# Moving the low-half split of the normalised, transposed activations from GpSimd to VectorE in `norm_split`

A Trainium2 kernel in raw Bass, reviewed for correctness before it was run.

## The reference

~~~python
import numpy as np
import jax
import jax.numpy as jnp
def _softmax(x, axis=-1):
    return jax.nn.softmax(x, axis=axis)
def _gelu(x):
    return jax.nn.gelu(x, approximate=True)
def _silu(x):
    return jax.nn.silu(x)
def _sigmoid(x):
    return jax.nn.sigmoid(x)
def _layernorm(x, axis=-1, eps=1e-05):
    m = jnp.mean(x, axis=axis, keepdims=True)
    v = jnp.var(x, axis=axis, keepdims=True)
    return (x - m) / jnp.sqrt(v + eps)
def _scatter_add(tgt, idx, src, axis=0):
    return tgt.at[idx].add(src)
def _segment_sum(src, seg, n):
    return jax.ops.segment_sum(src, seg, n)
kernel_name = 'mk_macaron_d2_jaxref_r8_a1f1e8'
def setup_inputs(seed: int=0):
    np.random.seed(seed)
    _w = jnp.asarray
    def _L0_attn_setup():
        import jax, jax.numpy as jnp
        import numpy as np
        import math
        NUM_HEADS = 16
        D_MODEL = 128
        B, T = (1, 512)
        key = jax.random.key(seed)
        kx, kq, kk, kv, ko = jax.random.split(key, 5)
        s = 1.0 / math.sqrt(D_MODEL)
        return {'x': jax.random.normal(kx, (B, T, D_MODEL), dtype=jnp.float32), 'Wq': jax.random.normal(kq, (D_MODEL, D_MODEL), dtype=jnp.float32) * s, 'Wk': jax.random.normal(kk, (D_MODEL, D_MODEL), dtype=jnp.float32) * s, 'Wv': jax.random.normal(kv, (D_MODEL, D_MODEL), dtype=jnp.float32) * s, 'Wo': jax.random.normal(ko, (D_MODEL, D_MODEL), dtype=jnp.float32) * s}
    _L0_attn_in = _L0_attn_setup()
    def _L0_ffn_setup():
        import jax, jax.numpy as jnp
        import numpy as np
        NUM_EXPERTS = 4
        key = jax.random.key(seed)
        ks = jax.random.split(key, 8)
        B, L, H = (8, 256, 128)
        F = 4 * H
        s = 0.02
        x = jax.random.normal(ks[0], (B, L, H), dtype=jnp.float32)
        Wr = jax.random.normal(ks[1], (H, NUM_EXPERTS), dtype=jnp.float32) * s
        br = jnp.zeros((NUM_EXPERTS,), dtype=jnp.float32)
        We1 = jax.random.normal(ks[2], (NUM_EXPERTS, H, F), dtype=jnp.float32) * s
        be1 = jnp.zeros((NUM_EXPERTS, F), dtype=jnp.float32)
        We2 = jax.random.normal(ks[3], (NUM_EXPERTS, F, H), dtype=jnp.float32) * s
        be2 = jnp.zeros((NUM_EXPERTS, H), dtype=jnp.float32)
        return {'x': x, 'Wr': Wr, 'br': br, 'We1': We1, 'be1': be1, 'We2': We2, 'be2': be2}
    _L0_ffn_in = _L0_ffn_setup()
    def _L1_attn_setup():
        import jax, jax.numpy as jnp
        import numpy as np
        H = 16
        LN_EPS = 1e-05
        key = jax.random.key(seed)
        ks = jax.random.split(key, 10)
        B, N, D = (2, 256, 128)
        s = 1.0 / np.sqrt(D).astype(np.float32)
        x = jax.random.normal(ks[0], (B, N, D), jnp.float32)
        Wq = jax.random.normal(ks[1], (D, D), jnp.float32) * s
        Wk = jax.random.normal(ks[2], (D, D), jnp.float32) * s
        Wv = jax.random.normal(ks[3], (D, D), jnp.float32) * s
        Wo = jax.random.normal(ks[4], (D, D), jnp.float32) * s
        bq = jnp.zeros((D,), jnp.float32)
        bk = jnp.zeros((D,), jnp.float32)
        bv = jnp.zeros((D,), jnp.float32)
        bo = jnp.zeros((D,), jnp.float32)
        beta = jnp.ones((H,), jnp.float32)
        t = jnp.ones((H,), jnp.float32)
        ln_w = jnp.ones((D,), jnp.float32)
        ln_b = jnp.zeros((D,), jnp.float32)
        return {'x': x, 'Wq': Wq, 'bq': bq, 'Wk': Wk, 'bk': bk, 'Wv': Wv, 'bv': bv, 'Wo': Wo, 'bo': bo, 'beta': beta, 't': t, 'ln_w': ln_w, 'ln_b': ln_b}
    _L1_attn_in = _L1_attn_setup()
    def _L1_ffn_setup():
        import jax, jax.numpy as jnp
        import numpy as np
        B, S, D, M, E, K = (2, 256, 128, 176, 8, 2)
        key = jax.random.key(seed)
        k0, k1, k2, k3, k4 = jax.random.split(key, 5)
        scale = 0.02
        return {'x': jax.random.normal(k0, (B, S, D), dtype=jnp.float32), 'w_gate': jax.random.normal(k1, (D, E), dtype=jnp.float32) * scale, 'w_g': jax.random.normal(k2, (E, D, M), dtype=jnp.float32) * scale, 'w_u': jax.random.normal(k3, (E, D, M), dtype=jnp.float32) * scale, 'w_d': jax.random.normal(k4, (E, M, D), dtype=jnp.float32) * scale}
    _L1_ffn_in = _L1_ffn_setup()
    _d = {'L0_attn_x': _L0_attn_in['x'], 'L0_attn_Wq': _L0_attn_in['Wq'], 'L0_attn_Wk': _L0_attn_in['Wk'], 'L0_attn_Wv': _L0_attn_in['Wv'], 'L0_attn_Wo': _L0_attn_in['Wo'], 'L0_ffn_Wr': _L0_ffn_in['Wr'], 'L0_ffn_br': _L0_ffn_in['br'], 'L0_ffn_We1': _L0_ffn_in['We1'], 'L0_ffn_be1': _L0_ffn_in['be1'], 'L0_ffn_We2': _L0_ffn_in['We2'], 'L0_ffn_be2': _L0_ffn_in['be2'], 'L1_attn_Wq': _L1_attn_in['Wq'], 'L1_attn_bq': _L1_attn_in['bq'], 'L1_attn_Wk': _L1_attn_in['Wk'], 'L1_attn_bk': _L1_attn_in['bk'], 'L1_attn_Wv': _L1_attn_in['Wv'], 'L1_attn_bv': _L1_attn_in['bv'], 'L1_attn_Wo': _L1_attn_in['Wo'], 'L1_attn_bo': _L1_attn_in['bo'], 'L1_attn_beta': _L1_attn_in['beta'], 'L1_attn_t': _L1_attn_in['t'], 'L1_attn_ln_w': _L1_attn_in['ln_w'], 'L1_attn_ln_b': _L1_attn_in['ln_b'], 'L1_ffn_w_gate': _L1_ffn_in['w_gate'], 'L1_ffn_w_g': _L1_ffn_in['w_g'], 'L1_ffn_w_u': _L1_ffn_in['w_u'], 'L1_ffn_w_d': _L1_ffn_in['w_d']}
    _x0 = _d['L0_attn_x']
    _d['L0_attn_x'] = jax.random.normal(jax.random.fold_in(jax.random.key(seed), 1), (4, 1024, 128), dtype=_x0.dtype)
    del _x0
    return _d
def reference(L0_attn_x, L0_attn_Wq, L0_attn_Wk, L0_attn_Wv, L0_attn_Wo, L0_ffn_Wr, L0_ffn_br, L0_ffn_We1, L0_ffn_be1, L0_ffn_We2, L0_ffn_be2, L1_attn_Wq, L1_attn_bq, L1_attn_Wk, L1_attn_bk, L1_attn_Wv, L1_attn_bv, L1_attn_Wo, L1_attn_bo, L1_attn_beta, L1_attn_t, L1_attn_ln_w, L1_attn_ln_b, L1_ffn_w_gate, L1_ffn_w_g, L1_ffn_w_u, L1_ffn_w_d):
    def _L0_attn_ref(x, Wq, Wk, Wv, Wo):
        import jax, jax.numpy as jnp
        import numpy as np
        import math
        NUM_HEADS = 16
        D_MODEL = 128
        B, T = (1, 512)
        Bx, Tx, D = x.shape
        H = NUM_HEADS
        dk = D // H
        q = (x @ Wq.T).reshape(Bx, Tx, H, dk)
        k = (x @ Wk.T).reshape(Bx, Tx, H, dk)
        v = (x @ Wv.T).reshape(Bx, Tx, H, dk)
        scores = jnp.einsum('bthd,bshd->bhts', q, k) / math.sqrt(dk)
        causal_mask = jnp.triu(jnp.ones((Tx, Tx), dtype=bool), k=1)
        scores = jnp.where(causal_mask, jnp.float32(-jnp.inf), scores).astype(jnp.float32)
        attn = jax.nn.softmax(scores, axis=-1)
        out = jnp.einsum('bhts,bshd->bthd', attn, v).reshape(Bx, Tx, D)
        return out @ Wo.T
    def _L0_ffn_ref(x, Wr, br, We1, be1, We2, be2):
        import jax, jax.numpy as jnp
        import numpy as np
        NUM_EXPERTS = 4
        logits = jnp.einsum('blh,he->ble', x, Wr) + br
        top_expert = jnp.argmax(logits, axis=-1)
        mask = jax.nn.one_hot(top_expert, NUM_EXPERTS, dtype=x.dtype)
        out = jnp.zeros_like(x)
        for e in range(NUM_EXPERTS):
            h1 = jax.nn.relu(jnp.einsum('blh,hf->blf', x, We1[e]) + be1[e])
            oe = jnp.einsum('blf,fh->blh', h1, We2[e]) + be2[e]
            out = out + mask[..., e:e + 1] * oe
        return out
    def _L1_attn_ref(x, Wq, bq, Wk, bk, Wv, bv, Wo, bo, beta, t, ln_w, ln_b):
        import jax, jax.numpy as jnp
        import numpy as np
        H = 16
        LN_EPS = 1e-05
        B, N, D = x.shape
        dh = D // H
        def proj(W, b):
            return (x @ W.T + b).reshape(B, N, H, dh).transpose(0, 2, 1, 3)
        Q, K, V = (proj(Wq, bq), proj(Wk, bk), proj(Wv, bv))
        S = jnp.einsum('bhnd,bhmd->bhnm', Q, K) / dh ** 0.5
        W_tau = jax.nn.softmax(S, axis=-1)
        b_ = beta.reshape(1, H, 1, 1)
        t_ = t.reshape(1, H, 1, 1)
        W_sigma = 1.0 / ((1.0 + jnp.abs(S) / b_) ** 2 + t_ ** 2)
        W_sigma = W_sigma / W_sigma.sum(axis=-1, keepdims=True)
        tau = jnp.einsum('bhnm,bhmd->bhnd', W_tau, V).transpose(0, 2, 1, 3).reshape(B, N, D)
        sigma = jnp.einsum('bhnm,bhmd->bhnd', W_sigma, V).transpose(0, 2, 1, 3).reshape(B, N, D)
        f = 0.5 * tau + 0.5 * sigma
        y = f @ Wo.T + bo
        mu = y.mean(axis=-1, keepdims=True)
        var = jnp.mean((y - mu) ** 2, axis=-1, keepdims=True)
        out = x + ln_w * (y - mu) * jax.lax.rsqrt(var + LN_EPS) + ln_b
        return out
    def _L1_ffn_ref(x, w_gate, w_g, w_u, w_d):
        import jax, jax.numpy as jnp
        import numpy as np
        B, S, D, M, E, K = (2, 256, 128, 176, 8, 2)
        scores = x @ w_gate
        topk_scores, topk_idx = jax.lax.top_k(scores, K)
        topk_probs = jax.nn.softmax(topk_scores, axis=-1)
        gating = jnp.sum(jax.nn.one_hot(topk_idx, E, dtype=topk_probs.dtype) * topk_probs[..., None], axis=-2)
        hidden = jax.nn.silu(jnp.einsum('bsd,edm->ebsm', x, w_g)) * jnp.einsum('bsd,edm->ebsm', x, w_u)
        expert_out = jnp.einsum('ebsm,emd->ebsd', hidden, w_d)
        y = jnp.einsum('bse,ebsd->bsd', gating, expert_out)
        return y
    x = L0_attn_x
    x = x + 0.5 * _L0_ffn_ref(_layernorm(x, axis=-1), L0_ffn_Wr, L0_ffn_br, L0_ffn_We1, L0_ffn_be1, L0_ffn_We2, L0_ffn_be2)
    x = x + _L0_attn_ref(_layernorm(x, axis=-1), L0_attn_Wq, L0_attn_Wk, L0_attn_Wv, L0_attn_Wo)
    x = x + 0.5 * _L0_ffn_ref(_layernorm(x, axis=-1), L0_ffn_Wr, L0_ffn_br, L0_ffn_We1, L0_ffn_be1, L0_ffn_We2, L0_ffn_be2)
    x = x + 0.5 * _L1_ffn_ref(_layernorm(x, axis=-1), L1_ffn_w_gate, L1_ffn_w_g, L1_ffn_w_u, L1_ffn_w_d)
    x = x + _L1_attn_ref(_layernorm(x, axis=-1), L1_attn_Wq, L1_attn_bq, L1_attn_Wk, L1_attn_bk, L1_attn_Wv, L1_attn_bv, L1_attn_Wo, L1_attn_bo, L1_attn_beta, L1_attn_t, L1_attn_ln_w, L1_attn_ln_b)
    x = x + 0.5 * _L1_ffn_ref(_layernorm(x, axis=-1), L1_ffn_w_gate, L1_ffn_w_g, L1_ffn_w_u, L1_ffn_w_d)
    return x
_drawn_inputs = setup_inputs
def setup_inputs(seed=0):
    import zlib
    import numpy as np
    out = dict(_drawn_inputs(seed))
    spreads = {'L0_ffn_br': (0.0, 0.1),
     'L0_ffn_be1': (0.0, 0.1),
     'L0_ffn_be2': (0.0, 0.1),
     'L1_attn_bq': (0.0, 0.606),
     'L1_attn_bk': (0.0, 0.8),
     'L1_attn_bv': (0.0, 0.1),
     'L1_attn_bo': (0.0, 0.1),
     'L1_attn_beta': (1.0, 0.6),
     'L1_attn_t': (1.0, 0.6),
     'L1_attn_ln_w': (1.0, 0.2),
     'L1_attn_ln_b': (0.0, 0.1)}
    factors = {'L1_ffn_w_gate': 8.0, 'L1_ffn_w_g': 8.0, 'L1_ffn_w_u': 8.0, 'L1_ffn_w_d': 8.0}
    for name, (base, spread) in spreads.items():
        noise = np.random.default_rng([zlib.crc32(name.encode()), seed]).standard_normal(out[name].shape)
        drawn = base * np.exp(spread * noise) if base else spread * noise
        out[name] = jnp.asarray(drawn.astype(out[name].dtype))
    for name, factor in factors.items():
        out[name] = (out[name] * factor).astype(out[name].dtype)
    return out
~~~

## The kernel before

This version passed the check below.

Parts that the change does not touch are left out, as marked.

~~~python
from contextlib import ExitStack
import numpy as np
import concourse.bass as bass
from concourse import mybir
F32 = mybir.dt.float32
F16 = mybir.dt.float16
BF16 = mybir.dt.bfloat16
I32 = mybir.dt.int32
ALU = mybir.AluOpType
ACT = mybir.ActivationFunctionType
AX = mybir.AxisListType
P = 128
B, T, D = 4, 1024, 128
H, DH = 16, 8
TOK = B * T
NT = TOK // P
TT = T // P
HEADS = B * H
CH = 512
NCH = TOK // CH
LN_EPS = 1e-5
E0, F0 = 4, 512
# ... lines 23 to 25 left out
SPLIT = 3
MAX_PARTS = 2
PROD = SPLIT * SPLIT * DH
ONES_ROW = 96
RING = 4
SIGN_OFF = 0x7FFFFFFF
WSCALE = 64.0
REGION = TOK + P
SLOTS0 = NT + E0 - 1
PADS = E0 + SLOTS0 - NT
ROWS = E0 * REGION + (SLOTS0 - NT) * P
REC = D + 1
FW = 5 * F0 + D
# ... lines 39 to 45 left out
class Mem:
    def __init__(self, nc, ctx, tag):
        self.nc, self.ctx, self.tag, self.sems = nc, ctx, tag, []
    def sb(self, name, shape, dt=F32):
        return self.ctx.enter_context(self.nc.sbuf_tensor(f"{self.tag}_{name}", shape, dt))
    def ps(self, name, shape, dt=F32):
        return self.ctx.enter_context(self.nc.psum_tensor(f"{self.tag}_{name}", shape, dt))
    def sem(self, name):
        self.sems.append(self.ctx.enter_context(self.nc.semaphore(f"{self.tag}_{name}")))
# ... lines 55 to 64 left out
def norm_split(nc, tag, X, XNT, ident, split, router, incoming=None, front=None):
    XH, XL = split
    wr, router_in, router_loads, score = router
    XR, YR = 3, 4
    with ExitStack() as ctx:
# ... lines 70 to 73 left out
        xn = m.sb("xn", [P, XR, 4, D])
        pt = m.ps("pt", [P, 2, CH])
        psr = m.ps("psr", score.shape)
        summed, stats_done, mv_done, ve_ready, ln_var, rs_ready, newton, scaled = (
            m.sem(x) for x in ("summed", "stats", "mvs", "ve", "lnv", "rsr", "newton", "scaled"))
        xn_ready, turned, high_done, evacuated, low_done, routed, scored = (
            m.sem(x) for x in ("xnr", "turned", "high", "evac", "low", "routed", "scored"))
        came = [m.sem(f"came{c}") for c in range(NCH)]
        if front:
            F, w, weights_in = front
            woT, bo, lw, lb = w[5:]
            loads = ATTENTION_LOADS[True]
# ... lines 86 to 94 left out
        y_normed, lb_added, weighted = (m.sem(x) for x in ("ynormed", "lbadded", "weighted"))
        steps = range(0 if front else 2, NCH + 6)
        def tiles(c):
            return slice(4 * c, 4 * c + 4)
        def inside(c):
            return 0 <= c < NCH
        with nc.Block() as block:
            if incoming is not None:
                @block.sync
                def _(sp):
                    for c in range(NCH):
                        sp.dma_start(XNT[:, c * CH:(c + 1) * CH].rearrange("p (k d) -> p k d", d=D),
                                     incoming[c * CH:(c + 1) * CH, :].rearrange("(k p) d -> p k d", p=P))\
                            .then_inc(came[c], 16)
            @block.vector
            def _(dve):
                def statistics(c, src, st, st_done, agg, agg_done, var, var_ready):
                    for q in range(4):
                        nc.vector.bn_stats(st[:, 4 * c + q, :], src[:, q, :]).then_inc(st_done, 1)
                    for q in range(4):
                        dve.wait_ge(st_done, 4 * c + q + 1)
                        nc.vector.bn_aggr(agg[:, 4 * c + q, :], st[:, 4 * c + q, :]).then_inc(agg_done, 1)
                    dve.wait_ge(agg_done, 4 * c + 4)
                    nc.vector.tensor_scalar(var[:, tiles(c)], agg[:, tiles(c), 1], LN_EPS, None, ALU.add)\
                        .then_inc(var_ready, 1)
                def scale(c, var_ready, root_ready, steps_done, root, t, var, inverse, agg, shift, done):
                    k = tiles(c)
                    dve.wait_ge(var_ready, c + 1)
                    dve.wait_ge(root_ready, c + 1)
                    link = Chain(dve, steps_done, 3 * c)
                    link(nc.vector.tensor_tensor(t[:, k], root[:, k], root[:, k], ALU.mult))
                    link(nc.vector.scalar_tensor_tensor(t[:, k], t[:, k], -0.5, var[:, k], ALU.mult, ALU.mult))
                    link(nc.vector.scalar_tensor_tensor(inverse[:, k], t[:, k], 1.5, root[:, k], ALU.add, ALU.mult))
                    nc.vector.scalar_tensor_tensor(shift[:, k], agg[:, k, 0], -1.0, inverse[:, k], ALU.mult, ALU.mult)\
                        .then_inc(done, 1)
                def attended(c):
                    dve.wait_ge(y_done, c + 1)
                    nc.vector.tensor_tensor(y[:, c % YR], psy[:, c % 2], bo[:].unsqueeze(1).broadcast_to([P, 4, D]),
                                            ALU.add).then_inc(y_in, 1)
                    dve.wait_ge(y_in, c + 1)
                    statistics(c, y[:, c % YR], ystats, ystats_done, ymv, ymv_done, yve, yve_ready)
                def rows(c):
                    if front:
                        dve.wait_ge(lb_added, c + 1)
                        dve.wait_ge(weighted, c + 1)
                        nc.vector.tensor_tensor(X[:, tiles(c), :], X[:, tiles(c), :], y[:, c % YR], ALU.add)\
                            .then_inc(summed, 1)
                        dve.wait_ge(summed, c + 1)
                    if incoming is not None:
                        dve.wait_ge(came[c], 16)
                        nc.vector.tensor_tensor(X[:, tiles(c), :], X[:, tiles(c), :],
                                                XNT[:, c * CH:(c + 1) * CH].rearrange("p (k d) -> p k d", d=D), ALU.add)\
                            .then_inc(summed, 1)
                        dve.wait_ge(summed, c + 1)
                    statistics(c, X[:, tiles(c), :], stats, stats_done, mv, mv_done, ve, ve_ready)
                if front:
                    dve.wait_ge(weights_in, loads)
                for s in steps:
                    if front and inside(s - 1):
                        attended(s - 1)
                    if inside(s - 3):
                        rows(s - 3)
                    if front and inside(s - 1):
                        scale(s - 1, yve_ready, yrs_ready, ynewton, yrs, yt, yve, yrstd, ymv, yoffset, yscaled)
                    if inside(s - 3):
                        scale(s - 3, ve_ready, rs_ready, newton, rs, t1, ve, rstd, mv, offset, scaled)
            @block.gpsimd
            def _(pool):
                def weigh(c):
                    pool.wait_ge(y_normed, 4 * c + 4)
                    nc.gpsimd.tensor_tensor(y[:, c % YR], y[:, c % YR], lw[:].unsqueeze(1).broadcast_to([P, 4, D]),
                                            ALU.mult).then_inc(weighted, 1)
                def low(c):
                    cols = slice(c * CH, (c + 1) * CH)
                    pool.wait_ge(evacuated, c + 1)
                    pool.wait_ge(high_done, c + 1)
                    nc.gpsimd.tensor_tensor(XL[:, cols], XNT[:, cols], XH[:, cols], ALU.subtract).then_inc(low_done, 1)
                if front:
                    pool.wait_ge(weights_in, loads)
                    for c in range(NCH):
                        nc.gpsimd.tensor_tensor(X[:, tiles(c), :], X[:, tiles(c), :],
                                                lb[:].unsqueeze(1).broadcast_to([P, 4, D]), ALU.add).then_inc(lb_added, 1)
                for s in steps:
                    if front and inside(s - 2):
                        weigh(s - 2)
                    if inside(s - 5):
                        low(s - 5)
            @block.scalar
            def _(act):
                nc.scalar.preload_act_table_set("natural_log_exp_and_others")
                def copy_in(c):
                    act.wait_ge(f_turned, c + 1)
                    if c >= 2:
                        act.wait_ge(y_done, c - 1)
                    nc.scalar.activation(fT[:, c % 2, :], ptr[:, c % 2, :], ACT.Copy).then_inc(f_copied, 1)
                def root(c, var_ready, var, out, logged, ready):
                    act.wait_ge(var_ready, c + 1)
                    nc.scalar.activation(out[:, tiles(c)], var[:, tiles(c)], ACT.Ln).then_inc(logged, 1)
                    act.wait_ge(logged, c + 1)
                    nc.scalar.activation(out[:, tiles(c)], out[:, tiles(c)], ACT.Exp, scale=-0.5).then_inc(ready, 1)
                def normalise_y(c):
                    act.wait_ge(yscaled, c + 1)
                    for q in range(4):
                        k = 4 * c + q
                        nc.scalar.activation(y[:, c % YR, q, :], y[:, c % YR, q, :], ACT.Identity,
                                             bias=yoffset[:, k:k + 1], scale=yrstd[:, k:k + 1]).then_inc(y_normed, 1)
                def normalise(c):
                    act.wait_ge(scaled, c + 1)
                    if c >= XR:
                        act.wait_ge(turned, c - XR + 1)
                    for q in range(4):
                        k = 4 * c + q
                        nc.scalar.activation(xn[:, c % XR, q, :], X[:, k, :], ACT.Identity, bias=offset[:, k:k + 1],
                                             scale=rstd[:, k:k + 1]).then_inc(xn_ready, 1)
                def evacuate(c):
                    cols = slice(c * CH, (c + 1) * CH)
                    act.wait_ge(turned, c + 1)
                    nc.scalar.activation(XH[:, cols], pt[:, c % 2, :], ACT.Copy).then_inc(high_done, 1)
                    nc.scalar.activation(XNT[:, cols], pt[:, c % 2, :], ACT.Copy).then_inc(evacuated, 1)
                for s in steps:
                    if front and inside(s - 2):
                        normalise_y(s - 2)
                    if inside(s - 4):
                        normalise(s - 4)
                    if front and inside(s):
                        copy_in(s)
                    if front and inside(s - 1):
                        root(s - 1, yve_ready, yve, yrs, yln_var, yrs_ready)
                    if inside(s - 3):
                        root(s - 3, ve_ready, ve, rs, ln_var, rs_ready)
                    if inside(s - 5):
                        evacuate(s - 5)
                act.wait_ge(routed, 1)
                nc.scalar.activation(score[:], psr[:], ACT.Copy).then_inc(scored, 1)
            @block.tensor
            def _(pe):
                def turn_in(c):
                    if c >= 2:
                        pe.wait_ge(f_copied, c - 1)
                    for q in range(4):
                        last = nc.tensor.transpose(ptr[:, c % 2, q * P:(q + 1) * P], F[4 * c + q], ident[:])
                    last.then_inc(f_turned, 1)
                def project(c):
                    pe.wait_ge(f_copied, c + 1)
                    if c >= 2:
                        pe.wait_ge(y_in, c - 1)
                    for q in range(4):
                        last = nc.tensor.matmul(psy[:, c % 2, q, :], fT[:, c % 2, q * P:(q + 1) * P], woT[:],
                                                start=True, stop=True)
                    last.then_inc(y_done, 1)
                def turn(c):
                    pe.wait_ge(xn_ready, 4 * c + 4)
                    if c >= 2:
                        pe.wait_ge(evacuated, c - 1)
                    for q in range(4):
                        last = nc.tensor.transpose(pt[:, c % 2, q * P:(q + 1) * P], xn[:, c % XR, q, :], ident[:])
                    last.then_inc(turned, 1)
                def route(c):
                    pe.wait_ge(evacuated, c + 1)
                    for k in range(4 * c, 4 * c + 4):
                        last = nc.tensor.matmul(psr[:, k, :], XNT[:, k * P:(k + 1) * P], wr[:], start=True, stop=True)
                    if c == NCH - 1:
                        last.then_inc(routed, 1)
                pe.wait_ge(router_in, router_loads)
                if front:
                    pe.wait_ge(weights_in, loads)
                for s in steps:
                    if front and inside(s - 1):
                        project(s - 1)
                    if front and inside(s):
                        turn_in(s)
                    if inside(s - 5):
                        turn(s - 5)
                    if inside(s - 6):
                        route(s - 6)
        m.clear_sems()
def first_argmax(link, nc, onehot, score, top, pref, eq, rank, n):
    link(nc.vector.tensor_reduce(top[:], score[:], AX.X, ALU.max))
    link(nc.vector.tensor_tensor(eq[:], score[:], top[:].unsqueeze(2).broadcast_to([P, NT, n]), ALU.is_equal))
    link(nc.vector.tensor_tensor(pref[:], eq[:], rank[:].unsqueeze(1).broadcast_to([P, NT, n]), ALU.mult))
    link(nc.vector.tensor_reduce(eq[:, :, 0], pref[:], AX.X, ALU.max))
    link(nc.vector.tensor_tensor(onehot[:], pref[:], eq[:, :, 0:1].broadcast_to([P, NT, n]), ALU.is_equal))
def load_ffn0(m, w, sem):
    wr = m.sb("wr", [P, E0])
    br = m.sb("br", [P, E0])
    pick = m.sb("pick", [P, P], F16)
    tri = m.sb("tri", [P, P], BF16)
    base = m.sb("base", [P, NT + 1, E0], BF16)
    plan = m.sb("plan", [P, E0 + NT + SLOTS0])
    consts = (tri, base, plan[:, 0:E0], plan[:, E0:E0 + NT], plan[:, E0 + NT:])
    def load(eng):
        eng.dma_start(wr[:], w["Wr"]).then_inc(sem, 16)
        eng.dma_start(br[:], w["br"].unsqueeze(0).broadcast_to([P, E0])).then_inc(sem, 16)
        eng.dma_start(tri[:], w["tri"]).then_inc(sem, 16)
        eng.dma_start(base[:].rearrange("p t e -> p (t e)"), w["base"]).then_inc(sem, 16)
        eng.dma_start(plan[:], w["plan"]).then_inc(sem, 16)
    return (wr, br, pick), consts, load
FFN0_LOADS = 16 * 5
def load_ffn1(m, w, sem, rank, rank_values):
    wgate = m.sb("wgate", [P, E1])
# ... lines 295 to 299 left out
class Start:
    def __init__(self, m, nc, pairs, V, stacks, f0w, be1, be2, pick, x_parts, x_tiles, loads):
# ... lines 302 to 307 left out
        homes = [v[:, 0:n0].rearrange("p (e f) -> p e f", e=E0), v[:, n0:2 * n0].rearrange("p (e f) -> p e f", e=E0),
                 qf[:, 0:n1], qf[:, n1:2 * n1], kf[:, 0:n1].rearrange("p (k d) -> p k d", d=D)]
        self.pairs = [(home, src, high, low) for home, (src, high, low) in zip(homes, pairs)]
        nb = E0 * (F0 + D)
        self.bias = kf[0:64, n1:n1 + nb].rearrange("p (e f) -> p e f", e=E0)
# ... lines 313 to 315 left out
        self.raw_in = [m.sem(f"raw_in{i}") for i in range(len(pairs))]
        self.high_done, self.low_done, self.bias_in, self.zeroed, self.bias_done, self.picked, self.bias_low = (
            m.sem(x) for x in ("w_high", "w_low", "bias_in", "b_zeroed", "b_high", "picked", "b_low"))
    def load(self, sp):
# ... lines 320 to 343 left out
    def high(self, act, i):
        home, _, high, _ = self.pairs[i]
        act.wait_ge(self.raw_in[i], 16)
        self.nc.scalar.activation(high, home, ACT.Copy, scale=WSCALE).then_inc(self.high_done, 1)
    def high_bias(self, act):
        act.wait_ge(self.bias_in, 64)
# ... lines 350 to 352 left out
        self.nc.scalar.activation(self.biases[0:1], self.bias[0:1], ACT.Copy, scale=WSCALE).then_inc(self.bias_done, 1)
    def low(self, dve, i):
        home, _, high, low = self.pairs[i]
        dve.wait_ge(self.high_done, i + 1)
        self.nc.vector.scalar_tensor_tensor(low, home, WSCALE, high, ALU.mult, ALU.subtract).then_inc(self.low_done, 1)
    def low_bias(self, dve):
        dve.wait_ge(self.bias_done, 1)
        dve.wait_ge(self.zeroed, 1)
        self.nc.vector.scalar_tensor_tensor(self.biases[32:33], self.bias[32:33], WSCALE, self.bias_high[32:33],
                                            ALU.mult, ALU.subtract).then_inc(self.bias_low, 1)
def route_experts(nc, tag, X, XNT, ident, rank, w, weights_in, consts, f0w, rows_d, y_d, tab, sent, returned, n,
                  start=None, ident_in=None):
    G = 8
    GT = NT // G
    wr, br, pick, tri, base, first, steps, numbers = (*w, *consts)
    R, S, W = 12, len(returned), 6
    with ExitStack() as ctx:
# ... lines 370 to 395 left out
        ones = m.sb("ones", [P, P], BF16)
        pt = m.ps("pt", [P, 4, CH])
        psr = m.ps("psr", [P, 2, GT, P])
        pos = m.ps("pos", [P, 2, GT, P])
        stats_done, mv_done, ve_ready, ln_var, rs_ready = (m.sem(x) for x in ("stats", "mvs", "ve", "lnv", "rsr"))
        chain, xn_ready, turned, evacuated, rstd_ready = (m.sem(x) for x in ("chain", "xnr", "turned", "evac", "rstdr"))
        routed, choice, chosen, counted, hit, placed = (
            m.sem(x) for x in ("routed", "choice", "chosen", "counted", "hit", "placed"))
# ... lines 404 to 412 left out
        ysb = m.sb("ysb", [P, S, D])
        psx, psh = pt[:, 0:2, :], pt[:, 2:4, :]
        psy = psr[:].rearrange("p b t n -> p b (t n)")
        loaded = [m.sem(f"loaded{r}") for r in range(R)]
        rows_turned, xh_done, xl_done, slot_in, h_done, hid_done, high_done, low_done, y_done, y_out = (
            m.sem(x) for x in ("rturned", "xh", "xl", "slotin", "h", "hid", "high", "low", "y", "yout"))
        stages = range(SLOTS0 + 3)
        def inside(j):
            return 0 <= j < SLOTS0
        def back(j):
            r = j % S
            return returned[r], 16 * (n * len(range(r, SLOTS0, S)) + j // S + 1)
        with nc.Block() as block:
            @block.vector
            def _(dve):
                def statistics(g):
# ... lines 429 to 432 left out
                    for k in range(g * GT, (g + 1) * GT):
                        dve.wait_ge(stats_done, k + 1)
                        nc.vector.bn_aggr(mv[:, k, :], stats[:, k, :]).then_inc(mv_done, 1)
                    tiles = slice(g * GT, (g + 1) * GT)
                    dve.wait_ge(mv_done, (g + 1) * GT)
                    nc.vector.tensor_scalar(ve[:, tiles], mv[:, tiles, 1], LN_EPS, None, ALU.add).then_inc(ve_ready, 1)
                def scales(g):
                    tiles = slice(g * GT, (g + 1) * GT)
                    dve.wait_ge(ve_ready, g + 1)
                    dve.wait_ge(rs_ready, g + 1)
# ... lines 443 to 451 left out
                def choose(g):
                    t = slice(g * GT, (g + 1) * GT)
                    logits = psr[:, g % 2, 0, 0:GT * E0].rearrange("p (t e) -> p t e", e=E0)
                    dve.wait_ge(routed, g + 1)
# ... lines 456 to 471 left out
                def locate(g):
                    t = slice(g * GT, (g + 1) * GT)
                    dve.wait_ge(chosen, g + 1)
                    dve.wait_ge(counted, g + 1)
# ... lines 476 to 489 left out
                link = Chain(dve, table)
                link(nc.vector.tensor_tensor(held[:], ahead, first[:], ALU.subtract))
                link(nc.vector.tensor_tensor(more[:], held[:].unsqueeze(2).broadcast_to([P, E0, NT]),
                                             steps[:].unsqueeze(1).broadcast_to([P, E0, NT]), ALU.is_gt))
                link(nc.vector.tensor_reduce(tiles_of[:], more[:], AX.X, ALU.add))
                link(nc.vector.tensor_copy(ends[:, 0:1], tiles_of[:, 0:1]))
# ... lines 496 to 513 left out
                def low_x(j):
                    dve.wait_ge(rows_turned, j + 1)
                    dve.wait_ge(xh_done, j + 1)
                    if j >= 3:
                        dve.wait_ge(h_done, j - 2)
                    nc.vector.tensor_tensor(xl[:, j % 3, :], psx[:, j % 2, 0:P], xh[:, j % 3, :], ALU.subtract)\
                        .then_inc(xl_done, 1)
                def low(j):
                    dve.wait_ge(high_done, j + 1)
                    dve.wait_ge(hid_done, j + 1)
                    if j >= 3:
                        dve.wait_ge(y_done, j - 2)
                    nc.vector.tensor_tensor(hidl[:, j % 3, :], hid[:, j % 2, :], hidh[:, j % 3, :], ALU.subtract)\
                        .then_inc(low_done, 1)
                if start:
                    start.low(dve, 0)
                    start.low(dve, 1)
                    start.low_bias(dve)
                    dve.wait_ge(start.low_done, 2)
                    dve.wait_ge(start.bias_done, 2)
                    dve.wait_ge(start.bias_low, 1)
                weights(0)
                weights(1)
                for i in range(2, len(start.pairs) if start else 0):
                    start.low(dve, i)
                for s in stages:
                    if inside(s):
                        low_x(s)
                    if inside(s + 2):
                        weights(s + 2)
                    if inside(s - 1):
                        low(s - 1)
            @block.gpsimd
            def _(pool):
# ... lines 548 to 592 left out
            def _(act):
                nc.scalar.preload_act_table_set("natural_log_exp_and_others")
                def evacuate(c):
                    act.wait_ge(turned, c + 1)
                    nc.scalar.activation(XNT[:, c * CH:(c + 1) * CH], pt[:, c % 4, :], ACT.Copy).then_inc(evacuated, 1)
                def normalise(g):
                    act.wait_ge(away_ready, g + 1)
# ... lines 600 to 602 left out
                for s in range(G + 1):
                    if s < G:
                        tiles = slice(s * GT, (s + 1) * GT)
                        act.wait_ge(ve_ready, s + 1)
                        nc.scalar.activation(rs[:, tiles], ve[:, tiles], ACT.Ln).then_inc(ln_var, 1)
# ... lines 608 to 624 left out
                def relu(j):
# ... lines 626 to 628 left out
                    if j >= 2:
                        act.wait_ge(low_done, j - 1)
                    nc.scalar.activation(hidh[:, j % 3, :], psh[:, j % 2, :], ACT.Relu, scale=1.0 / WSCALE)\
                        .then_inc(high_done, 1)
                    nc.scalar.activation(hid[:, j % 2, :], psh[:, j % 2, :], ACT.Relu, scale=1.0 / WSCALE)\
                        .then_inc(hid_done, 1)
# ... lines 635 to 640 left out
                for s in stages:
                    if inside(s):
                        high_x(s)
                    if inside(s - 1):
                        relu(s - 1)
                    if inside(s - 3):
                        result(s - 3)
            @block.tensor
            def _(pe):
                def turn(c):
                    if c >= 4:
                        pe.wait_ge(evacuated, c - 3)
                    pe.wait_ge(xn_ready, 4 * c + 4)
                    for q in range(4):
                        last = nc.tensor.transpose(pt[:, c % 4, q * P:(q + 1) * P], rec[:, 4 * c + q, 0:D], ident[:])
                    last.then_inc(turned, 1)
                def route(c):
                    pe.wait_ge(evacuated, c + 1)
                    if c >= 2:
                        pe.wait_ge(choice, 5 * (c - 2) + 1)
# ... lines 661 to 698 left out
                def hidden(j):
# ... lines 700 to 702 left out
                    if j >= 2:
                        pe.wait_ge(high_done, j - 1)
                        pe.wait_ge(hid_done, j - 1)
                    for q in range(FT0):
# ... lines 707 to 713 left out
                def output(j):
                    pe.wait_ge(low_done, j + 1)
                    pe.wait_ge(high_done, j + 1)
                    if j >= 2:
                        pe.wait_ge(y_out, j - 1)
# ... lines 719 to 735 left out
def ffn1(nc, tag, X, spare, split, score, ident, rank, w, parts, weights_in, out=None):
    LAG = 6
    TURN = 5
    PIECES = ((1, 2, 1), (4, 2, 2), (6, 2, 3), (9, 1, 0))
    with ExitStack() as ctx:
# ... lines 741 to 743 left out
        XH, XL = split
# ... lines 745 to 786 left out
        with nc.Block() as block:
# ... lines 788 to 795 left out
            def _(pool):
                def widen(c, p):
# ... lines 798 to 801 left out
                    nc.gpsimd.tensor_copy(wide[:, p], gate[:, bass.ds(4 * c, 4), :].unsqueeze(3)
                                          .broadcast_to([P, 4, E1, P // E1])).then_inc(widened, 1)
                def low(c, p, k):
                    pool.wait_ge(high_done, KT1 * c + k + 1)
                    nc.gpsimd.tensor_tensor(hidl[p][:, k, :], hid[:, k % 4, :], hidh[p][:, k, :], ALU.subtract)\
                        .then_inc(low_done, 1)
                def body(c, p):
                    live = not after(c)
# ... lines 810 to 817 left out
            def _(pe):
# ... lines 819 to 827 left out
                def step(c, p, k):
# ... lines 829 to 834 left out
                    for out, highs, lows, done in ((psg, wgh, wgl, g_done), (psu, wuh, wul, u_done)):
                        high, low = (part[:, k * P:(k + 1) * P] for part in (highs, lows))
                        nc.tensor.matmul(out[:, b, :], high, xh, start=True, stop=False)
                        nc.tensor.matmul(out[:, b, :], high, xl, start=False, stop=False)
                        nc.tensor.matmul(out[:, b, :], low, xh, start=False, stop=True).then_inc(done, 1)
                def output(c, p, q):
                    if q == 0:
                        pe.wait_ge(low_done, KT1 * c + KT1)
                    if not known(4 * c + q, 2):
                        pe.wait_ge(added, 4 * c + q - (1 if isinstance(c, int) or q != 1 else 0))
# ... lines 845 to 867 left out
            def _(act):
# ... lines 869 to 876 left out
                def high(c, p, k):
                    act.wait_ge(hid_done, KT1 * c + k + 1)
                    if k == 0 and not known(c, 2):
                        act.wait_ge(y_done, 4 * (c - 1))
                    nc.scalar.activation(hidh[p][:, k, :], hid[:, k % 4, :], ACT.Copy).then_inc(high_done, 1)
                def body(c, p):
                    live = not after(c)
# ... lines 884 to 894 left out
            def _(dve):
                link = Chain(dve, chain)
                def gates(k):
                    if k == 0:
                        first_argmax(link, nc, one1, score, top, pref, eq, rank, E1)
                    if k == 1:
                        link(nc.vector.scalar_tensor_tensor(rest[:], one1[:], -3.0e38, score[:], ALU.mult, ALU.add))
                        first_argmax(link, nc, one2, rest, top2, pref, eq, rank, E1)
                        nc.vector.tensor_tensor(pr[:, 0, :], top2[:], top[:], ALU.subtract).then_inc(e2, 1)
                    if k == 4:
                        dve.wait_ge(e2, 2)
# ... lines 906 to 914 left out
                def product(c, p, k):
# ... lines 916 to 921 left out
                    nc.vector.tensor_tensor(su[k], psu[:, b, :], sg[:, b, :], ALU.mult).then_inc(su_done, 1)
                def weigh(c, p, k):
                    s = KT1 * c + k
                    if k == 0:
                        dve.wait_ge(turned, c + 1)
                    dve.wait_ge(su_done, s + 1)
                    if not known(s, 3):
                        dve.wait_ge(low_done, s - 2)
                    nc.vector.tensor_tensor(hid[:, k % 4, :], psm[:, p, :], su[k], ALU.mult)\
                        .then_inc(hid_done, 1)
# ... lines 932 to 967 left out
ATTENTION_LOADS = (16 * 4, 16 * 10)
def norm_project(nc, tag, X, XNT, V, qd, kd, ident, w, weights_in, biased, ones, cleared, stack_loads, paired=False,
                 incoming=None, constants=None, sharpness=None, add_to_x=False, clears=None):
    wqT, wkT, wvT, bq, bv = w[:5]
    XR = 3
    with ExitStack() as ctx:
# ... lines 974 to 993 left out
        EARLY = 6
# ... lines 995 to 1001 left out
        with nc.Block() as block:
# ... lines 1003 to 1038 left out
            def _(pool):
                if clears:
                    clear_stacks(pool, *clears, cleared)
                if sharpness:
# ... lines 1043 to 1048 left out
                    for b in range(B):
                        link(nc.gpsimd.tensor_scalar(par[:, b * H:(b + 1) * H, 0], bt[:, 0, :], 2.0, None, ALU.mult))
                        link(nc.gpsimd.tensor_tensor(par[:, b * H:(b + 1) * H, 1], one[:, 0, :], one[:, 1, :], ALU.add))
                def low(i):
                    pool.wait_ge(mid_done, i + 1)
                    nc.gpsimd.tensor_tensor(parts[:, i % 4, 2, :], rest[:, i % 4, :], parts[:, i % 4, 1, :],
                                            ALU.subtract).then_inc(lo_done, 1)
                def add(c):
                    pool.wait_ge(xn_ready, 4 * c + 4)
# ... lines 1058 to 1066 left out
            def _(pe):
                def project(c, n):
                    i = 2 * c + n
                    if n == 0:
                        pe.wait_ge(evacuated, c + 1)
                    if i >= 4:
                        pe.wait_ge(rest_done, i - 3)
# ... lines 1074 to 1078 left out
                def turn(c):
                    pe.wait_ge(xn_ready, 4 * c + 4)
                    if c >= 2:
                        pe.wait_ge(evacuated, c - 1)
                    for q in range(4):
                        last = nc.tensor.transpose(pt[:, c % 2, q * P:(q + 1) * P], xn[:, c % XR, q, :], ident[:])
# ... lines 1085 to 1102 left out
            def _(act):
# ... lines 1104 to 1120 left out
                def evacuate(c):
                    act.wait_ge(turned, c + 1)
                    nc.scalar.activation(XNT[:, c * CH:(c + 1) * CH], pt[:, c % 2, :], ACT.Copy).then_inc(evacuated, 1)
                def high(i):
                    act.wait_ge(q_done, i + 1)
# ... lines 1126 to 1147 left out
            def _(dve):
# ... lines 1149 to 1175 left out
                def rest_of(i):
# ... lines 1177 to 1179 left out
                    nc.vector.scalar_tensor_tensor(rest[:, i % 4, :], psq[:, i % 4, :],
                                                   bq[:, i % 2:i % 2 + 1] if biased else 0.0,
                                                   parts[:, i % 4, 0, :], ALU.add, ALU.subtract).then_inc(rest_done, 1)
                def values(c):
                    dve.wait_ge(v_done, c + 1)
# ... lines 1185 to 1254 left out
STACK_DMAS = 2 * SPLIT
# ... lines 1256 to 1262 left out
CLEARS = 4
# ... lines 1264 to 1273 left out
HALF = 64
PART_ROWS = DH * SPLIT * (SPLIT + 1) // 2
STRIPS = TT // 2
def strip_at(t):
    return (t % 2) * STRIPS + t // 2
def attend_causal(nc, tag, V, F, qd, kd, ident, stacks, loaded, steps, units, stack_in):
    SLOTS = HEADS // 2
    UNROLL = RING
    LT = 2
    SC = DH ** -0.5
    MAXIMA = [(5, 1), (2, 0), (5, 0), (7, 1), (0, 0), (3, 0), (6, 1), (4, 1), (6, 0), (7, 0), (4, 0), (1, 0)]
    ORDER = [0, 2, 4, 3, 1, 6, 5, 7]
    NP = len(MAXIMA)
    def first(t, g):
        return min(STRIPS, (t + 1 - g) // 2)
    WEIGHTS = []
# ... lines 1290 to 1296 left out
    WEIGHED = [5, 6, 9, 10, 11, NP + 1, NP + 2, NP + 3]
    with ExitStack() as ctx:
        m = Mem(nc, ctx, tag)
        Q, K = ([stack[:, RING + r, :] for r in range(RING)] for stack in stacks)
# ... lines 1301 to 1315 left out
        PAIR_LOADS = 16 * 2 * STACK_DMAS
        ROW_LOADS = 16 * 2 * MAX_PARTS
# ... lines 1318 to 1335 left out
        with nc.Block() as block:
# ... lines 1337 to 1388 left out
            def _(pe):
# ... lines 1390 to 1408 left out
                def scores_tau(s, sm, j, y):
# ... lines 1410 to 1421 left out
                    last.then_inc(tau_mm, 1)
                def weigh(s, j, n):
                    t = ORDER[n]
                    pe.wait_ge(masked, TT * s + n + 1)
# ... lines 1426 to 1556 left out
def attend_both(nc, tag, V, F, par, qd, kd, ident, stacks, scratch, stack_in):
    SLOTS = HEADS * TT // 2
    PER = TT // 2
    UNROLL = PER * RING
    LS, LT, LE, LP = 5, 7, 7, 8
    EARLY = 4
    SC = DH ** -0.5
    CUT = 49 * T // 64
    WIDE = TT * (DH + 1)
    with ExitStack() as ctx:
        m = Mem(nc, ctx, tag)
        Q, K = ([stack[:, r, :] for r in range(RING)] for stack in stacks)
# ... lines 1569 to 1593 left out
        STACK_LOADS, HEAD_LOADS, ROW_LOADS = 16 * STACK_DMAS, 16 * 2, 16 * MAX_PARTS
# ... lines 1595 to 1619 left out
        with nc.Block() as block:
# ... lines 1621 to 1676 left out
            def _(pe):
                pe.wait_ge(vh_cleared, 1)
                def scores(out, lhsT, rhs, t, rows_, sem):
# ... lines 1680 to 1682 left out
                    last.then_inc(sem, 1)
                def weigh(it, j, s, i):
                    lag = LP + i
                    h, k, r = head(it, j, lag), (j - lag) % PER, (j - lag) % 4
# ... lines 1687 to 1859 left out
def program(nc, x, out, w, stop=99):
    x_v = x.rearrange("b (t p) d -> p (b t) d", p=P)
    out_v = out.rearrange("b (t p) d -> p (b t) d", p=P)
    qd = nc.dram_tensor("q_parts", (SPLIT, HEADS, DH, T), BF16, kind="Internal").ap()
    kd = nc.dram_tensor("k_parts", (SPLIT, HEADS, DH, T), BF16, kind="Internal").ap()
    rows_d = nc.dram_tensor("routed_rows", (ROWS, REC), F32, kind="Internal").ap()
    y_d = nc.dram_tensor("expert_rows", (TOK + PADS * P, D), F32, kind="Internal").ap()
    with ExitStack() as ctx:
        m = Mem(nc, ctx, "all")
        X = m.sb("X", [P, NT, D])
        XNT = m.sb("XNT", [P, TOK])
        V = m.sb("V", [P, HEADS, TT, DH + 1])
# ... lines 1872 to 1902 left out
        F = XNT[:].rearrange("p (t h d) -> p t h d", h=HEADS, t=TT)
# ... lines 1904 to 1909 left out
        def attention_first():
            with ExitStack() as inner:
                above, units = ([inner.enter_context(nc.sbuf_tensor(f"{n}{i}", [P, P], BF16)) for i in range(2)]
# ... lines 1913 to 1925 left out
        def ffn_second(tag, out=None, incoming=None, front=None):
            with ExitStack() as inner:
                split = [inner.enter_context(nc.sbuf_tensor(f"{tag}_{n}", [P, TOK], F16)) for n in ("XH", "XL")]
                score = inner.enter_context(nc.sbuf_tensor(f"{tag}_score", [P, NT, E1], F32))
# ... lines 1930 to 1946 left out
def kernel(**inputs):
# ... lines 1948 to 1977 left out
    arrays["rank"] = _np.tile(_np.arange(E1, 0, -1, dtype=_np.float32), (P, 1))
# ... lines 1979 to 1983 left out
    for n, a in arrays.items():
        named[f"in_{n}_dram"] = a
        aps[n] = nc.dram_tensor(f"in_{n}_dram", a.shape, _mybir.dt.from_np(a.dtype), kind="ExternalInput").ap()
    out = nc.dram_tensor("out_0_dram", (B, T, D), _mybir.dt.float32, kind="ExternalOutput").ap()
# ... lines 1988 to 1991 left out
~~~

## The change

The fp16 remainder `XL` is now computed on VectorE straight from the transposed tile in PSUM, instead of on GpSimd from the fp32 copy in `XNT`. It runs one pipeline step after the evacuation, and TensorE waits for it before reusing the PSUM buffer. This frees GpSimd to do only the layer-norm weight work of the fused front path, so `weigh` becomes a plain loop. The subtraction no longer waits for the `XNT` copy.

~~~diff
--- before.py
+++ after.py
@@ -146,13 +146,19 @@
                                                 XNT[:, c * CH:(c + 1) * CH].rearrange("p (k d) -> p k d", d=D), ALU.add)\
                             .then_inc(summed, 1)
                         dve.wait_ge(summed, c + 1)
                     statistics(c, X[:, tiles(c), :], stats, stats_done, mv, mv_done, ve, ve_ready)
+                def low(c):
+                    cols = slice(c * CH, (c + 1) * CH)
+                    dve.wait_ge(high_done, c + 1)
+                    nc.vector.tensor_tensor(XL[:, cols], pt[:, c % 2, :], XH[:, cols], ALU.subtract).then_inc(low_done, 1)
                 if front:
                     dve.wait_ge(weights_in, loads)
                 for s in steps:
                     if front and inside(s - 1):
                         attended(s - 1)
+                    if inside(s - 6):
+                        low(s - 6)
                     if inside(s - 3):
                         rows(s - 3)
                     if front and inside(s - 1):
                         scale(s - 1, yve_ready, yrs_ready, ynewton, yrs, yt, yve, yrstd, ymv, yoffset, yscaled)
@@ -163,23 +169,15 @@
                 def weigh(c):
                     pool.wait_ge(y_normed, 4 * c + 4)
                     nc.gpsimd.tensor_tensor(y[:, c % YR], y[:, c % YR], lw[:].unsqueeze(1).broadcast_to([P, 4, D]),
                                             ALU.mult).then_inc(weighted, 1)
-                def low(c):
-                    cols = slice(c * CH, (c + 1) * CH)
-                    pool.wait_ge(evacuated, c + 1)
-                    pool.wait_ge(high_done, c + 1)
-                    nc.gpsimd.tensor_tensor(XL[:, cols], XNT[:, cols], XH[:, cols], ALU.subtract).then_inc(low_done, 1)
                 if front:
                     pool.wait_ge(weights_in, loads)
                     for c in range(NCH):
                         nc.gpsimd.tensor_tensor(X[:, tiles(c), :], X[:, tiles(c), :],
                                                 lb[:].unsqueeze(1).broadcast_to([P, 4, D]), ALU.add).then_inc(lb_added, 1)
-                for s in steps:
-                    if front and inside(s - 2):
-                        weigh(s - 2)
-                    if inside(s - 5):
-                        low(s - 5)
+                    for c in range(NCH):
+                        weigh(c)
             @block.scalar
             def _(act):
                 nc.scalar.preload_act_table_set("natural_log_exp_and_others")
                 def copy_in(c):
@@ -245,8 +243,9 @@
                 def turn(c):
                     pe.wait_ge(xn_ready, 4 * c + 4)
                     if c >= 2:
                         pe.wait_ge(evacuated, c - 1)
+                        pe.wait_ge(low_done, c - 1)
                     for q in range(4):
                         last = nc.tensor.transpose(pt[:, c % 2, q * P:(q + 1) * P], xn[:, c % XR, q, :], ident[:])
                     last.then_inc(turned, 1)
                 def route(c):
~~~

## The check

The check is the build for the chip, then a run in the instruction-level simulator with its race detector on. The run must end, and the outputs must be finite and agree with the reference within bounds. The ways it can end:

A. it passes
B. a data race: two accesses to the same memory (SBUF, PSUM or DRAM) that nothing orders, a PSUM bank conflict among them
C. a semaphore race: a wait that different increments can meet, or an increment or clear that is not ordered with a wait and can change what the wait sees
D. deadlock or hang: instructions wait on each other for ever, whether the build finds the cycle, the simulator stops, or the run times out
E. NaN or inf turns up in an output or on the way
F. wrong values: finite, but they differ from the reference by more than the check allows
G. a read of memory that was never written or still holds another tile's data, or an access out of bounds
H. the build refuses the kernel: no space, an operand or instruction that the hardware rules do not allow, or a check of the builder such as low-precision accumulation
I. the chip stops the program with an error

## The review, before the run

Sizes: `NCH` = 4096/512 = 8. `pt` is `[P, 2, CH]` in fp32, so each half `pt[:, c % 2, :]` is 2 KiB, one whole bank. The steps run to 13 in both modes, so `low(s - 6)` covers c = 0..7, each once.

**PSUM bank of `pt`, ScalarE against VectorE (least trusted).** ScalarE's `evacuate(c)` reads the bank twice. The first read writes `XH` and does `.then_inc(high_done, 1)`; the second writes `XNT` and does `.then_inc(evacuated, 1)`. The new `low(c)` has only `dve.wait_ge(high_done, c + 1)` before reading the same `pt[:, c % 2, :]`. That wait releases VectorE exactly when ScalarE starts its second read of that bank, over all 128 partitions.

No other wait closes the gap.
- In step c+6 VectorE first runs `attended(c+5)`, which needs `y_done`. That traces back to ScalarE's `copy_in(c+5)`, which stands before `evacuate(c)` in ScalarE's step c+5.
- VectorE's `scale` calls in step c+5 wait on `root`, which also precedes `evacuate(c)`.
- `rows(c+3)` comes after `low(c)` in the same step, and traces back only to `normalise_y(c+3)`.

The overlap is also likely in time. At s = 11, 12 and 13 neither `rows` nor `attended` has work left. VectorE then sits on `high_done` 6, 7 and 8 and fires at once, while ScalarE spends 512 elements per partition copying the same bank to `XNT`.

The old `low` read SBUF and waited on `evacuated`, so this pairing did not exist. The Trainium skill's PSUM page counts two engines on one bank and quadrant as a collision, ScalarE read with VectorE read included, with an error and mostly wrong data for the readers. The bytes themselves have no read/write hazard, so the result depends on whether the detector applies the bank rule to two reads. `dve.wait_ge(evacuated, c + 1)` in `low` would have closed it.

**`pt`, TensorE against VectorE: safe.** The write reaches VectorE through `turned`, ScalarE, then `high_done`. `attended` already relies on such a transitive path when it reuses `y`. Reuse by `turn(c)` is held by `pe.wait_ge(low_done, c - 1)`, so `low(c-2)` is finished. `turn(c+1)` writes the other bank.

**Deadlock: none found.** `turn(c)` in PE step c+5 needs `low(c-2)` from VectorE step c+4. That needs `evacuate(c-2)` from ScalarE step c+3, which needs `turn(c-2)` from PE step c+3. The first two edges go to an earlier step, and the last stays in the same step; none goes to a later one.

**Counts.** `low_done` reaches 8 and TensorE asks for 1 to 6. `high_done` reaches 8 and VectorE asks for 1 to 8. Each has one incrementing engine, and clearing still happens after the block.

**GpSimd order: safe.** All eight `lb_added` precede the eight `weigh` calls, as before. `weigh(c)` waits on `y_normed` 4c+4. `rows(c)` still waits on both `lb_added` and `weighted`. Without `front` GpSimd has no work here, which nothing waits for.

**`XH`, `XL`, `XNT`: safe.** `XH` columns are ordered by `high_done`. `XL` has one writer in this block and is consumed later. `XNT` is no longer read by `low`; `route` still waits on `evacuated`.

**Operand rules: safe.** There is one PSUM input and one SBUF input, both `[P, 512]` starting at partition 0, with an SBUF output. `low_x` in `route_experts` already uses the same form.

**Numerics: safe.** `XNT` was a plain fp32 copy of `pt`, so `pt - XH` gives the same remainder.

**Space: unchanged.** No tensor or semaphore is added.

Chances: A 36, B 57, C 1, D 2, E 0.5, F 1, G 0.5, H 1, I 1.

Forecast: B

## The result

The version failed with a data race.

~~~text
PsumBankConflict: PSUM bank conflict (core 0): DVE READ(n4_pt) and the earlier Activation READ(n4_pt) both use PSUM bank 0, partitions 0-31, and nothing orders them: the earlier instruction is Activation instruction #927 and engine DVE is only synchronized with Activation instructions through #926. Two engines may not access one 2048-byte PSUM bank within the same 32-partition quadrant at the same time, reads included and whether or not their bytes overlap (here partitions 0-127 on Activation and 0-127 on DVE): the bank is one single-ported RAM per partition and the hardware does not arbitrate. On trn2 the NEFF runs to completion and NRT reports TRAINIUM_NC_ERROR_TYPE_PSUM_COLLISION (NRT_EXEC_COMPLETED_WITH_ERR, code 1004), a colliding read can return corrupted data and a colliding Activation or DVE write is mostly dropped; measured for every pairing of a PE write, an Activation read or write and a DVE read or write in one block, clean across quadrants and across banks. Order the two with a semaphore wait, or put them on different banks. (neuron-cc's scheduler fences such pairs, in a pass concourse does not run; Tile serializes the accesses to each PSUM bank.)
Prior Instruction I-13263 : ACT Activation out=[dt.float32@all_XNT_set:[[4096, 128], [1, 512]]] in=[dt.float32@n4_pt_set:[[1024, 128], [1, 512]], 0, 1, 0] func=ActivationFunctionType.Copy  update:S[n4_evac]++1
Current Instruction I-13089 : DVE TensorTensor wait:S[n4_high]>=1 out=[dt.float16@4_XL_set:[[4096, 128], [1, 512]]] in=[dt.float32@n4_pt_set:[[1024, 128], [1, 512]], dt.float16@4_XH_set:[[4096, 128], [1, 512]]] op=AluOpType.subtract  update:S[n4_low]++1
~~~

## The repair

A later version passed the same check. Against the failing version:

~~~diff
--- before.py
+++ after.py
@@ -144,18 +144,19 @@
                         dve.wait_ge(came[c], 16)
                         nc.vector.tensor_tensor(X[:, tiles(c), :], X[:, tiles(c), :],
                                                 XNT[:, c * CH:(c + 1) * CH].rearrange("p (k d) -> p k d", d=D), ALU.add)\
                             .then_inc(summed, 1)
                         dve.wait_ge(summed, c + 1)
                     statistics(c, X[:, tiles(c), :], stats, stats_done, mv, mv_done, ve, ve_ready)
                 def low(c):
                     cols = slice(c * CH, (c + 1) * CH)
                     dve.wait_ge(high_done, c + 1)
+                    dve.wait_ge(evacuated, c + 1)
                     nc.vector.tensor_tensor(XL[:, cols], pt[:, c % 2, :], XH[:, cols], ALU.subtract).then_inc(low_done, 1)
                 if front:
                     dve.wait_ge(weights_in, loads)
                 for s in steps:
                     if front and inside(s - 1):
                         attended(s - 1)
                     if inside(s - 6):
                         low(s - 6)
                     if inside(s - 3):
@@ -237,19 +238,18 @@
                     if c >= 2:
                         pe.wait_ge(y_in, c - 1)
                     for q in range(4):
                         last = nc.tensor.matmul(psy[:, c % 2, q, :], fT[:, c % 2, q * P:(q + 1) * P], woT[:],
                                                 start=True, stop=True)
                     last.then_inc(y_done, 1)
                 def turn(c):
                     pe.wait_ge(xn_ready, 4 * c + 4)
                     if c >= 2:
-                        pe.wait_ge(evacuated, c - 1)
                         pe.wait_ge(low_done, c - 1)
                     for q in range(4):
                         last = nc.tensor.transpose(pt[:, c % 2, q * P:(q + 1) * P], xn[:, c % XR, q, :], ident[:])
                     last.then_inc(turned, 1)
                 def route(c):
                     pe.wait_ge(evacuated, c + 1)
                     for k in range(4 * c, 4 * c + 4):
                         last = nc.tensor.matmul(psr[:, k, :], XNT[:, k * P:(k + 1) * P], wr[:], start=True, stop=True)
                     if c == NCH - 1:
~~~

## Which parts matter

Each of these was run through the same check:

- only the part of the repair at lines 153 to 153 (from `nc.vector.tensor_tensor(XL[:, cols], pt[:, c % 2, :], XH[:, cols], ALU`) of the failing version: passed the check
- only the part of the repair at lines 246 to 246 (from `pe.wait_ge(evacuated, c - 1)`) of the failing version: failed with a data race, as before

## Why

**The fault.** ScalarE's `evacuate(c)` reads one half of `pt` twice:

`nc.scalar.activation(XH[:, cols], pt[:, c % 2, :], ACT.Copy).then_inc(high_done, 1)`

`nc.scalar.activation(XNT[:, cols], pt[:, c % 2, :], ACT.Copy).then_inc(evacuated, 1)`

The change moved `low(c)` to VectorE. It now reads `pt[:, c % 2, :]` itself, behind a single wait, `dve.wait_ge(high_done, c + 1)`. That wait is met when the first copy ends. The second copy comes next in ScalarE's program and reads the same half. Each half is 512 fp32 values per partition, which is 2048 bytes and one bank. Nothing orders the second copy against VectorE's read.

In the version before, `low` ran on GpSimd, read `XNT` from SBUF and waited on `evacuated`. ScalarE was then the only engine that read `pt`.

**How the message comes about.** The VectorE instruction carries `wait:S[n4_high]>=1`. The wait value is `c + 1`, so this is `low(0)`. The prior instruction writes `XNT` and updates `n4_evac`, so it is the second copy in `evacuate`. The tool says VectorE is synchronized with ScalarE only through #926, while the conflicting copy is #927. The `high_done` copy stands directly before the `XNT` copy in the code, which fits #926.

No earlier VectorE wait helps. With `front`, `attended(c + 5)` precedes `low(c)` in step c+6 and depends on `copy_in(c + 5)`. ScalarE issues that before `evacuate(c)` in its step c+5. The `root` results that `scale` waits for in VectorE's step c+5 also come before that `evacuate(c)`. Without `front`, the `root` path alone remains, and it is just as early.

The two accesses are both reads, so no byte is at risk in the ordinary sense. The conflict is over the bank, over partitions 0-127 on both engines.

**The repair.** The added line `dve.wait_ge(evacuated, c + 1)` removes the fault. With it, VectorE starts only after the second copy of the same trip has finished. Run alone, this line passed the check. It is a cure: it adds the missing order between the two engines' accesses to the bank.

The deletion of `pe.wait_ge(evacuated, c - 1)` from `turn` has nothing to do with the cure. Run alone, it still failed with a data race. Once `low` waits on `evacuated`, the deleted wait is implied by the one that stays. `low_done` at c - 1 means that `low(c - 2)` has finished, and `low(c - 2)` had waited for `evacuated` at c - 1. In the failing version that chain did not exist, because `low(c - 2)` waited for `high_done` and not for `evacuated` at c - 1. Even there, other waits of TensorE covered the `XNT` copy. `route(c - 2)`, which TensorE issues one step before `turn(c)`, waits for `evacuated` at c - 1. `xn_ready` at 4c + 4 comes from `normalise(c)`, which ScalarE issues after `evacuate(c - 2)`.

**Not settled.** The message shows one conflict, in the `n4` call and for bank 0. Later trips and any other call of `norm_split` have the same code, but their outcome is not shown. The message states missing order and does not say that the two reads overlapped in time. Exchanging the two copies in `evacuate`, so that `high_done` follows the last read of `pt`, would also seem to order them (not run).

## On a chip

Yes, if the two reads overlap: the Trainium skill's page "PSUM — Partial Sum Buffer" reports that a ScalarE read and a VectorE read of one bank and quadrant raise `PSUM_COLLISION`, that the run completes with status 1004, and that colliding readers mostly get wrong data. Here that could corrupt `XL`, `XNT` or both. Whether the timing on a chip makes them overlap in this kernel was not run.

## The review in hindsight

The review named the right lines, the right letter and the line that repairs it. The deciding step was: "That wait releases VectorE exactly when ScalarE starts its second read of that bank". It then followed the latest VectorE waits before `low(c)`, those in `attended` and `scale`, back to ScalarE's program order and found their sources to precede `evacuate(c)`.

It left 36 on a pass because "the result depends on whether the detector applies the bank rule to two reads". The skill page it relied on lists read against read, and the check counts a PSUM bank conflict as a race, so more weight on B was justified.

The search for overlap at steps 11 to 13 bears on a chip's timing but was not needed. The tool objected already at `low(0)`, because the order was missing.

One small gap concerns the reuse of `pt`. The review says "Reuse by `turn(c)` is held by `pe.wait_ge(low_done, c - 1)`". For VectorE's read that is right. In the failing version ScalarE's `XNT` copy was held by `evacuated`, which `turn(c)` and, one step earlier, `route(c - 2)` wait for. The review did not mention this there.

## What to carry to other kernels

When work moves from an SBUF copy to the PSUM tile itself, list every engine that reads or writes that bank, and order each pair of engines, reads against reads included. If one engine reads a bank in several instructions, wait on the semaphore of the last of them, even when the needed data is ready after the first. Before deleting a wait as redundant, check in the code that the waits that stay imply the deleted one.
